# Two graph message-passing layers with normalised rows and gathered neighbour links

A Trainium2 kernel in raw Bass, and a series of changes to it. Each change is traced through the code, then its result is given.

The kernel runs two graph layers over blocks of 1024 nodes, eight rows per partition, with four more gathered link rows for each partition. The sync queue loads blocks into a ring of `X` slots and stores results, the gpsimd queue gathers link rows, the vector engine takes statistics and builds selection matrices, the scalar engine takes roots and applies the normalised ReLU, and the tensor engine transposes, aggregates and multiplies into eight PSUM banks. Layer 0 is unrolled from step `-GATHER_AHEAD` to just before `NB + LAG[0]`, with `beside` spreading the building of the link tables over its steps; layer 1 loops over a ring of nine slots. The vector and scalar engines work some blocks ahead of the current step, and counted semaphores such as `st_ready`, `sd_ready` and `norm_ready` order the engines block by block. After layer 0 each engine goes through `either` into `fast()` or `general()`.

## The inputs

The reference program's inputs, by name, type and shape:

~~~text
x: float32 [100000, 128]
src: int32 [125000]
dst: int32 [125000]
L0_gnn_W_self: float32 [128, 128]
L0_gnn_b_self: float32 [128]
L0_gnn_W_neigh: float32 [128, 128]
L0_gnn_b_neigh: float32 [128]
~~~

## The kernel

This version passes the check below. Parts that the changes do not touch are left out, as marked.

~~~python
from contextlib import ExitStack
import concourse.bass as bass
from concourse import mybir
f32 = mybir.dt.float32
bf16 = mybir.dt.bfloat16
i32 = mybir.dt.int32
ALU = mybir.AluOpType
ACT = mybir.ActivationFunctionType
AX = mybir.AxisListType
P = 128
D = 128
BT = 8
GT = 4
PAIRS = BT // 2
ROWS = BT + PAIRS
XW = 132
SLOTS = 64
RING = (10, 9)
EARLY = 6
HR = (2, 3)
HT = 5
BANKS = 5
LOT = (5, 3)
LAG = (3, 1)
MID = 7
GATHER_AHEAD = 6
STATS_AHEAD = 4
ROOT_AHEAD = 3
SHIFT_AHEAD = 2
EPS = 1e-5
SHIFT = 17
SAMPLE = 8
WIN = 208
LOOKED = 200
def padded_sizes(n, e):
    nodes = -(-n // (BT * P)) * (BT * P)
    edges = -(-e // P) * P
    assert edges - e <= nodes - n
    return nodes, edges, edges - e
def window_sizes(edges):
    per = -(-edges // (SAMPLE * P))
    return per, -(-(SAMPLE * P * per + WIN) // WIN) * WIN
def gnn(nc, x, src, dst, w_self, b_self, w_neigh, b_neigh, samples, pairs, out, loops):
    N, E = x.shape[0], src.shape[0]
    assert N < 1 << SHIFT and N % (BT * P) == 0 and dst.shape[0] == E + 1
    NB = N // (BT * P)
    NT = NB * BT
    ITERS = [(NB - GATHER_AHEAD - 1) // r for r in RING]
    ER = P
    EC = E // ER
    assert ER * EC == E
    TP = 112
    TB = NT // TP
    assert TP * TB == NT
    PER, REACH = window_sizes(E)
    LAST_SAMPLE = float(P * PER - 1)
    GROUP_BLOCKS = TP // BT
    COLS = GROUP_BLOCKS * PAIRS
    CHECKS = 8
    CUTS = (0, 6, 12)
    PRODUCTS = ((0, 1), (1, 2), (0, 2), (1, 0), (2, 1), (2, 0))
    LOOKUPS = (range(0, 2), range(2, TB))
    BEGIN = {2: 3, 3: 17, 4: 31, 5: 45, 6: 58}
    assert all(BEGIN[g] + 13 <= (GROUP_BLOCKS * g // LOT[0] - 1) * LOT[0] + LOT[0] - 1 - GATHER_AHEAD for g in BEGIN)
    COUNT_AT, SUM_AT, READ_AT = 74, 78, 80
    RUNS_AT = 84
    NO_LINK = float(1 << 26)
    TOP = float(P << SHIFT)
    NG = N // P
    def first(i, n):
        return isinstance(i, int) and i < n
    def place(l, turn, off):
        return turn * RING[l] + off, off % RING[l], turn + off // RING[l] + 1
    def there(l, turn, off):
        return not isinstance(turn, int) or 0 <= turn * RING[l] + off < NB
    def schedule(l, eng, step):
        if l == 0:
            for off in range(-GATHER_AHEAD, NB + LAG[0]):
                step(0, off)
            return
        for off in range(-GATHER_AHEAD, RING[l]):
            step(0, off)
        with eng.Fori(1, ITERS[l]) as turn:
            for off in range(RING[l]):
                step(turn, off)
        for off in range(ITERS[l] * RING[l], NB + LAG[0]):
            step(0, off)
    def group_of(i):
        return min(i, NB - 1) // GROUP_BLOCKS
    def joins_at(k):
        return 1 if k == 2 else next((g for g in BEGIN if BEGIN[g] + 11 == k), None)
    def table_parts(table, banks):
        for k, (b0, b1) in enumerate(((0, 4), (4, TB))):
            for a in range(2):
                q = slice(SLOTS * a, SLOTS * a + SLOTS)
                yield (table[q, TP // 2 * b0:TP // 2 * b1].rearrange("p (b t) -> p b t", b=b1 - b0),
                       banks[k][q, 0:TP * (b1 - b0)].rearrange("p (b t a) -> p b t a", b=b1 - b0, a=2)[:, :, :, a])
# ... lines 98 to 103 left out
    x1_table = nc.dram_tensor("x1_table", (N, XW), f32, kind="Internal").ap()
    sum_out = nc.dram_tensor("sum_out", (N, XW), f32, kind="Internal").ap()
    sum_in = nc.dram_tensor("sum_in", (N, XW), f32, kind="Internal").ap()
    ctx = ExitStack()
    with ctx:
        def sb(name, shape, dt=f32):
            return ctx.enter_context(nc.sbuf_tensor(name, shape, dt))
        def ps(name, shape):
            return ctx.enter_context(nc.psum_tensor(name, shape, f32))
        def sem(name):
            return ctx.enter_context(nc.semaphore(name))
# ... lines 115 to 127 left out
        parts1 = sb("parts1", [P, BT], bf16)
        es = sb("es", [ER, EC], i32)
        ed = sb("ed", [ER, EC], i32)
        S8 = sb("S8", [P, PER + 1], i32)
        S8f = sb("S8f", [P, PER + 1])
# ... lines 133 to 155 left out
        SRC = sb("SRC", [P, NT // 2 + max(LOT) * PAIRS], i32)
        DL = sb("DL", [P, NT // 2])
        DISL = sb("DISL", [P, NT // 2])
        SLOT = ROWS * XW
        X = sb("X", [P, max(RING), SLOT])
# ... lines 161 to 165 left out
        IDX = sb("IDX", [P, max(RING), PAIRS], i32)
        ST = sb("ST", [P, max(RING), ROWS, 3])
# ... lines 168 to 172 left out
        HW = [HR[l] * ROWS * D for l in range(2)]
        H = [work[:, 0:HW[l]].rearrange("p (a b c) -> p a b c", a=HR[l], b=ROWS) for l in range(2)]
        SW = [HR[l] * PAIRS * P for l in range(2)]
        SEL = [work[:, HW[l]:HW[l] + SW[l]].rearrange("p (a b c) -> p a b c", a=HR[l], b=PAIRS) for l in range(2)]
# ... lines 177 to 182 left out
        Y = [area[:, 0:HR[l] * BT * (XW, D)[l]].rearrange("p (a b) -> p a b", a=HR[l]) for l in range(2)]
        PADDED = -(-EC // P) * P
# ... lines 185 to 197 left out
        def own(l, s):
            w = (D, XW)[l]
            return X[:, s, 0:BT * w].rearrange("p (j d) -> p j d", j=BT)
        def got(s):
            return X[:, s, BT * XW:ROWS * XW].rearrange("p (k d) -> p k d", k=PAIRS)
        def row(l, s, r):
            return own(l, s)[:, r, 0:D] if r < BT else got(s)[:, r - BT, 0:D]
        def made(l, y):
            return Y[l][:, y, :].rearrange("p (j d) -> p j d", j=BT)
# ... lines 207 to 224 left out
        def out0(off, g):
            return p_O[(2 * off + g) % BANKS]
        outs1 = ((p_O[0], p_O[2]), (p_O[3], p_O[4]), p_T)
        banks_dis = (p_O[1], p_c)
        def found(b):
            bank, at = (p_T[0], b) if b in LOOKUPS[0] else (p_O[(b - 2) // 4], (b - 2) % 4)
            return bank[0:TP, (PER + 1) * at:(PER + 1) * (at + 1)]
        def turned(g):
            return p_c[:, TP:2 * TP]
        def product(m):
            return p_O[3 + m // 4][:, P * (m % 4):P * (m % 4) + P]
# ... lines 236 to 287 left out
        prod_ready = [sem(f"products_ready{g}") for g in range(2)]
        prod_used = [sem(f"products_used{g}") for g in range(2)]
        agg_ready = sem("aggregate_ready")
        s_runs = sem("link_counts_ready")
        s_roots = sem("link_count_roots")
        s_dis2 = sem("link_dis_doubled")
        s_disT = sem("link_dis_in_psum")
        s_disl = sem("link_dis_ready")
        used = dict(idx=(0, 1, 3), got=(0, 2, 3, 4), old=(0, 1, 3), var=(0, 2, 3), sd=(0, 2, 3), msg=(0, 1, 2, 3),
                    diag=(0, 1, 2, 3), keys=(0, 1, 2, 3), same=(0, 1, 3), sum=(0, 1, 3), new=range(5),
# ... lines 298 to 304 left out
        def _(sp):
# ... lines 306 to 309 left out
            sp.dma_start(brow[0:1, 1, :], b_neigh.rearrange("(a n) -> a n", a=1)).then_inc(s_w, 16)
            sp.dma_start(es[:, :], src.rearrange("(r c) -> r c", c=EC)).then_inc(s_edges, 16)
            sp.dma_start(ed[:, :], dst[0:E].rearrange("(r c) -> r c", c=EC)).then_inc(s_edges, 16)
            sp.dma_start(en[:, :], dst[1:E + 1].rearrange("(r c) -> r c", c=EC)).then_inc(s_edges, 16)
            def load(l, turn, off):
                i, s, _ = place(l, turn, off)
                source, w = ((x, D), (x1_table, XW))[l]
                sp.dma_start(X[:, s, 0:BT * w],
                             source[bass.ds(i * (BT * P), BT * P), :].rearrange("(p j) d -> p (j d)", p=P)
                             ).then_inc(x_loaded[s], 16)
# ... lines 320 to 322 left out
                sp.dma_start(target[bass.ds(i * (BT * P), BT * P), :].rearrange("(p j) d -> p (j d)", p=P),
                             Y[l][:, off % HR[l], 0:BT * w]).then_inc(stored[l][off % HR[l]], 16)
            def step(l, turn, off):
                old = off - LAG[l]
                if not there(l, turn, old):
                    return
                sp.wait_ge(y_ready[l], place(l, turn, old)[0] + 1)
                if there(l, turn, old + RING[l]):
                    load(l, turn, old + RING[l])
                store(l, turn, old)
            for s in range(EARLY):
                load(0, 0, s)
            sp.wait_ge(s_bpart, 3)
            sp.wait_ge(s_blank, 1)
            for k in range(3):
                sp.dma_start(bias3[k:k + 1, :], bpart[0:1, k, :, :].rearrange("p a b -> p (a b)")
                             ).then_inc(s_bias, 16)
            sp.wait_ge(s_found, 2)
            sp.wait_ge(s_facts, 2)
            sp.wait_ge(s_digits, 2 * len(CUTS))
            for s in range(EARLY, RING[0]):
                load(0, 0, s)
            schedule(0, sp, lambda turn, off: step(0, turn, off))
            for s in range(HR[0]):
                sp.wait_ge(stored[0][s], 16 * len(range(s, NB, HR[0])))
            def fast():
                for s in range(RING[1]):
                    load(1, 0, s)
                schedule(1, sp, lambda turn, off: step(1, turn, off))
                for s in range(HR[1]):
                    sp.wait_ge(stored[1][s], 16 * len(range(s, NB, HR[1])))
            def general():
                sp.wait_ge(g_clean, 1)
                for k, table in enumerate((sum_out, sum_in)):
                    with sp.Fori(0, NB) as i:
                        sp.dma_start(table[bass.ds(i * (BT * P), BT * P), :].rearrange("(p j) d -> p (j d)", p=P),
                                     g_zero).then_inc(g_zeroed, 16)
                    sp.wait_ge(g_zeroed, 16 * NB * (k + 1))
                for r, source, sums, target, w in ((2, x, sum_out, x1_table, XW), (4, x1_table, sum_in, out, D)):
                    sp.wait_ge(gs["put"][r - 1], 16 * EC)
                    def tile(n, r0):
                        v = D if r == 2 else XW
                        if not first(n, 1):
                            sp.wait_ge(gs["put"][r], 16 * n)
                        sp.dma_start(g_rows[:, 0:v], source[bass.ds(r0, P), 0:v]).then_inc(gs["got"][r], 16)
                        sp.dma_start(g_own, sums[bass.ds(r0, P), :]).then_inc(gs["got"][r], 16)
                        sp.dma_start(g_in, sum_in[bass.ds(r0, P), :]).then_inc(gs["got"][r], 16)
                        sp.wait_ge(gs["new"][r], n + 1)
                        sp.dma_start(target[bass.ds(r0, P), :], g_y[:, 0:w]).then_inc(gs["put"][r], 16)
                    tile(0, 0)
                    with sp.Fori(1, NG) as n:
                        tile(n, n * P)
                    sp.wait_ge(gs["put"][r], 16 * NG)
            either(sp, fast, general)
        @block.gpsimd
        def _(pool):
            nc.gpsimd.iota(starts, pattern=[[P, NT]], base=0, channel_multiplier=0,
                           allow_small_or_imprecise_dtypes=True).then_inc(s_const, 1)
            nc.gpsimd.iota(start[:, :], pattern=[[P * TP, TB]], base=0, channel_multiplier=P,
                           allow_small_or_imprecise_dtypes=True).then_inc(s_const, 1)
            nc.gpsimd.iota(S8f[:, PER:PER + 1], pattern=[[0, 1]], base=0, channel_multiplier=PER,
# ... lines 384 to 388 left out
            nc.gpsimd.iota(iota_n[:, :], pattern=[[1, P]], base=0, channel_multiplier=0,
                           allow_small_or_imprecise_dtypes=True).then_inc(s_const, 1)
            nc.gpsimd.iota(fillrow[:, :], pattern=[[BT * P, NB], [2, PAIRS]], base=0, channel_multiplier=BT,
                           allow_small_or_imprecise_dtypes=True).then_inc(s_const, 1)
            def window(b):
# ... lines 394 to 397 left out
            for b in LOOKUPS[0]:
                window(b)
            pool.wait_ge(s_ptr, len(LOOKUPS))
            for b in range(len(LOOKUPS[0]), TB):
                window(b)
# ... lines 403 to 455 left out
            def fast():
                for s in range(HR[0]):
                    pool.wait_ge(stored[0][s], 16 * len(range(s, NB, HR[0])))
                stage(1, 0, 0)
                schedule(1, pool, lambda turn, off: step(1, turn, off))
            def general():
                pool.wait_ge(g_zeroed, 16 * 2 * NB)
                for r, table, sums in ((0, x, sum_out), (1, None, sum_in), (3, x1_table, sum_in)):
                    if r == 3:
                        pool.wait_ge(gs["put"][2], 16 * NG)
                    def lot(c):
                        pool.wait_ge(gs["idx"][r], c + 1)
                        pool.sem_inc(idx_seen[0], 1)
                        if table is not None:
                            w = D if r == 0 else XW
                            nc.gpsimd.indirect_dma_start(
                                g_rows[0:ER, 0:w], None, table,
                                bass.IndirectOffsetOnAxis(ap=g_idx[0:ER, 1:2], axis=0)).then_inc(gs["got"][r], 16)
                        if not first(c, 1):
                            pool.wait_ge(gs["put"][r], 16 * c)
                            pool.sem_inc(idx_seen[0], 1)
                        nc.gpsimd.indirect_dma_start(
                            g_acc[0:ER, :], None, sums,
                            bass.IndirectOffsetOnAxis(ap=g_idx[0:ER, 0:1], axis=0)).then_inc(gs["old"][r], 16)
                        pool.wait_ge(gs["new"][r], c + 1)
                        pool.sem_inc(idx_seen[0], 1)
                        nc.gpsimd.indirect_dma_start(
                            sums, bass.IndirectOffsetOnAxis(ap=g_idx[0:ER, 0:1], axis=0),
                            g_new[0:ER, :], None).then_inc(gs["put"][r], 16)
                    lot(0)
                    with pool.Fori(1, EC) as c:
                        lot(c)
                    pool.wait_ge(gs["put"][r], 16 * EC)
            either(pool, fast, general)
        @block.scalar
        def _(act):
            def digit(n):
                act.wait_ge(s_part, n + 1)
                nc.scalar.activation(digits[:, n // 3, n % 3, 0:EC], part[:, n % 2, :], ACT.Copy, bias=1.0
                                     ).then_inc(s_digits, 1)
            def take_codes(g):
# ... lines 497 to 509 left out
            take_codes(0)
            for n in range(2, 2 * len(CUTS)):
                digit(n)
            def root(l, turn, off):
                i, s, _ = place(l, turn, off)
                act.wait_ge(st_ready[l], i + 1)
                nc.scalar.activation(sd[:, s, :], ST[:, s, :, 2], ACT.Sqrt, bias=eps[:, 0:1], scale=1.0 / D
                                     ).then_inc(sd_ready[l], 1)
            def normalise(l, turn, off, rows):
                i, s, _ = place(l, turn, off)
                y = off % HR[l]
                if rows[0] == 0:
                    act.wait_ge(norm_ready[l], i + 1)
                    if not first(i, HR[l]):
                        act.wait_ge((aT_ps, agg_ready)[l], i - HR[l] + 1)
                        if l == 1:
                            act.wait_ge(y_ready[1], i - HR[1] + 1)
                for r in rows:
                    o = H[l][:, y, r, :]
                    if l == 1 and r < BT:
                        o = outs1[y][r % 2][:, P * (r // 2):P * (r // 2) + P]
                    last = nc.scalar.activation(o, row(l, s, r), ACT.Relu,
                                                bias=shift[:, s, r:r + 1], scale=scale[:, s, r:r + 1])
                    if r in (BT - 1, ROWS - 2):
                        last.then_inc(h_ready[l], 1)
            def spill_h(turn, off, g):
                i, _, _ = place(0, turn, off)
                act.wait_ge(hT_ps, 2 * i + g + 1)
                if not first(i, HT):
                    act.wait_ge(prod_ready[g], i - HT + 1)
                nc.scalar.copy(hT[:, off % HT, g, :], p_T[g][:, :]).then_inc(hT_sb, 1)
            def spill_a(turn, off, g):
                i, _, _ = place(0, turn, off)
                act.wait_ge(aT_ps, i + 1)
                nc.scalar.copy(aT[:, off % 2, g, :], p_T[g][:, :]).then_inc(aT_sb, 1)
            def root_degrees(turn, off):
                i, _, _ = place(0, turn, off)
                act.wait_ge(counts_read, i + 1)
                nc.scalar.activation(sdeg[:, off % HT, :], p_c[:, 0:BT], ACT.Sqrt).then_inc(sdeg_ready, 1)
            def step0(turn, off):
                if there(0, turn, off + ROOT_AHEAD):
                    root(0, turn, off + ROOT_AHEAD)
                if there(0, turn, off):
                    spill_h(turn, off, 0)
                    spill_h(turn, off, 1)
                if there(0, turn, off - 1):
                    root_degrees(turn, off - 1)
                if there(0, turn, off + 1):
                    normalise(0, turn, off + 1, range(0, MID))
                if joins_at(off) is not None:
                    take_codes(joins_at(off))
                if off == RUNS_AT + 4:
                    act.wait_ge(s_runs, 1)
                    nc.scalar.activation(roots[:, :, :], upto[:, :, :], ACT.Sqrt, bias=ones[0:TP, 0:1]).then_inc(s_roots, 1)
                if there(0, turn, off):
                    spill_a(turn, off, 0)
                    spill_a(turn, off, 1)
                if there(0, turn, off + 1):
                    normalise(0, turn, off + 1, range(MID, ROWS - 1))
            def step1(turn, off):
                if there(1, turn, off + ROOT_AHEAD):
                    root(1, turn, off + ROOT_AHEAD)
                if there(1, turn, off + 1):
                    normalise(1, turn, off + 1, range(0, ROWS - 1))
            schedule(0, act, step0)
            act.wait_ge(s_disT, 1)
            for o, i in table_parts(DISL, banks_dis):
                last = nc.scalar.copy(o, i)
            last.then_inc(s_disl, 1)
            def fast():
                schedule(1, act, step1)
            def general():
                for r, n in ((0, EC), (2, NG), (3, EC)):
                    def root_of(c):
                        act.wait_ge(gs["var"][r], c + 1)
                        nc.scalar.activation(g_sd, g_mv[:, 1:2], ACT.Sqrt, bias=eps[:, 0:1]).then_inc(gs["sd"][r], 1)
                        if r == 2:
                            act.wait_ge(gs["diag"][r], c + 1)
                            nc.scalar.activation(g_c[:, 2:3], g_c[:, 1:2], ACT.Sqrt).then_inc(gs["keys"][r], 1)
                    root_of(0)
                    with act.Fori(1, n) as c:
                        root_of(c)
            either(act, fast, general)
        @block.tensor
        def _(pe):
# ... lines 595 to 604 left out
            pe.wait_ge(s_hot, 1)
            for b in range(TB):
                last = nc.tensor.matmul(found(b), hot[:, TP * b:TP * b + TP], S8f[:, :], start=True, stop=True)
                if b in (LOOKUPS[0][-1], TB - 1):
                    last.then_inc(s_found, 1)
            turn_codes(0)
            pe.wait_ge(s_facts, 2)
            pe.wait_ge(s_digits, 2 * len(CUTS))
            pairs_of = [(facts[:, 0, :], None), (facts[:, 1, :], facts[:, 2, :])]
            pairs_of += [(digits[:, 0, f, :], digits[:, 1, g, :]) for f, g in PRODUCTS]
            for m, (left, right) in enumerate(pairs_of):
                for c in range(0, PADDED, P):
                    other = ones3[:, :] if right is None else right[:, c:c + P]
                    last = nc.tensor.matmul(product(m), left[:, c:c + P], other, start=(c == 0), stop=(c == PADDED - P))
            last.then_inc(s_prod, 1)
            pe.wait_ge(s_wcopied, 1)
            pe.wait_ge(s_bias, 48)
            def transpose_h(turn, off, g):
                i, _, _ = place(0, turn, off)
                if not first(i, 1):
                    pe.wait_ge(aT_sb, 2 * i + g - 1)
                for j in range(GT):
                    last = nc.tensor.matmul(p_T[g][:, P * j:P * j + P], H[0][:, off % HR[0], 2 * j + g, :], ident[:, :],
                                            start=(j == 0), stop=False, is_transpose=True, skip_group_check=True)
                last.then_inc(hT_ps, 1)
# ... lines 630 to 661 left out
            def neighbours(turn, off, g):
                i, _, _ = place(0, turn, off)
                back, used = divmod(g + 1, 2)
                if not first(i, 3 - back):
                    pe.wait_ge(prod_used[used], i - 2 + back)
                if off == 1 and g == 1:
                    pe.wait_ge(s_prod_read, 1)
# ... lines 669 to 684 left out
            def step0(turn, off):
                this, last, before = (there(0, turn, off - k) for k in range(3))
                if this:
                    pe.wait_ge(h_ready[0], 2 * place(0, turn, off)[0] + 1)
                    transpose_h(turn, off, 0)
                    transpose_h(turn, off, 1)
                if last:
                    neighbours(turn, off - 1, 0)
                if before:
                    selves(turn, off - 2, 0)
                if this:
                    aggregate(turn, off)
                if last:
                    neighbours(turn, off - 1, 1)
                if off == NB:
                    pe.wait_ge(s_dis2, 1)
                    pe.wait_ge(prod_used[1], NB - 2)
                    pe.wait_ge(sdeg_ready, NB)
                    for b in range(TB):
                        c = TP * (b % 4)
                        turned_dis = nc.tensor.transpose(banks_dis[b // 4][:, c:c + TP],
                                                         dis2[:, b, :, :].rearrange("p a b -> p (a b)"), ident[0:TP, 0:TP])
                    turned_dis.then_inc(s_disT, 1)
                if before:
                    selves(turn, off - 2, 1)
            def step1(turn, off):
                i, _, _ = place(1, turn, off)
                p = off % HR[1]
                if not there(1, turn, off):
                    return
                pe.wait_ge(h_ready[1], 2 * i + 2)
                pe.wait_ge(row_ready[1], i + 1)
                pe.wait_ge(sel_ready[1], i + 1)
                for j in range(GT):
                    for g in range(2):
                        q = slice(SLOTS * g, SLOTS * g + SLOTS)
                        last = nc.tensor.matmul(outs1[p][g][:, P * j:P * j + P], SEL[1][q, p, j, :], H[1][q, p, BT + j, :],
                                                start=False, stop=(j == GT - 1), skip_group_check=True)
                last.then_inc(agg_ready, 1)
            schedule(0, pe, step0)
            def fast():
                schedule(1, pe, step1)
            def general():
                for g in range(2):
                    pe.wait_ge(prod_used[g], NB)
                pe.wait_ge(s_disl, 1)
                nc.tensor.matmul(p_n[0][:, 0:2 * D], ones[0:1, :], brow[0:1, :, :].rearrange("p a b -> p (a b)"),
                                 start=True, stop=True).then_inc(g_ord, 1)
                for r in (0, 1, 3):
                    def lot(c):
                        pe.wait_ge(gs["diag"][r], c + 1)
                        nc.tensor.matmul(p_c[0:ER, 0:ER], ones[0:ER, 0:ER], g_diag[0:ER, 0:ER],
                                         start=True, stop=True).then_inc(gs["keys"][r], 1)
                        pe.wait_ge(gs["same"][r], c + 1)
                        pe.wait_ge(gs["msg"][r], c + 1)
                        nc.tensor.matmul(p_s[0][0:ER, 0:XW], g_same[0:ER, 0:ER], g_msg[0:ER, :],
                                         start=True, stop=True).then_inc(gs["sum"][r], 1)
                    if r == 0:
                        pe.wait_ge(g_ord, 2)
                    lot(0)
                    with pe.Fori(1, EC) as c:
                        lot(c)
                    if r != 1:
                        continue
                    def tile(n):
                        pe.wait_ge(gs["msg"][2], n + 1)
                        nc.tensor.transpose(p_T[0][:, 0:P], g_h, ident[:, :])
                        nc.tensor.transpose(p_T[1][:, 0:P], g_own[:, 0:D], ident[:, :]).then_inc(gs["tT"][2], 1)
                        pe.wait_ge(gs["tS"][2], n + 1)
                        nc.tensor.matmul(p_s[0][:, 0:D], g_hT, wsT[:, :], start=True, stop=True)
                        nc.tensor.matmul(p_s[1][:, 0:D], g_aT, wnT[:, :], start=True, stop=True
                                         ).then_inc(gs["prod"][2], 1)
                    tile(0)
                    with pe.Fori(1, NG) as n:
                        tile(n)
            either(pe, fast, general)
        @block.vector
        def _(dve):
            steps = [0, None]
            V = nc.vector
            def wait_steps(step=None):
                step = steps[0] if step is None else step
                dve.wait_ge(s_dve, step if steps[1] is None else steps[1] + step)
            def counted(ins):
                steps[0] += 1
                ins.then_inc(s_dve, 1)
                return steps[0]
            def done(ins):
                wait_steps(counted(ins))
            V.memset(ones3[:, :], 1.0)
            V.memset(of_edges[:, :, EC:PADDED], 0.0).then_inc(s_facts, 1)
            dve.wait_ge(s_samples, 16)
            V.tensor_copy(S8f[:, 0:PER], S8[:, 0:PER])
# ... lines 778 to 805 left out
            def compare_edges():
                V.tensor_tensor(facts[:, 0, 0:EC], ed[:, :], en[:, :], ALU.is_gt)
                V.tensor_tensor(facts[:, 1, 0:EC], ed[:, :], en[:, :], ALU.not_equal)
                V.tensor_tensor(facts[:, 2, 0:EC], ed[:, :], es[:, :], ALU.is_equal).then_inc(s_facts, 1)
            def marks(b):
                w = win[:, b, :].rearrange("p (n k) -> p n k", k=2)
# ... lines 812 to 865 left out
            def count_full():
                done(V.tensor_scalar(cnt_in[:, :], codes[:, :, SLOTS - 1], 1.0, None, ALU.is_ge))
                done(V.tensor_reduce(rowsum[0:TP, 2:3], cnt_in[:, :], AX.X, ALU.add))
# ... lines 869 to 887 left out
            def links_of(part_of):
# ... lines 889 to 905 left out
                if part_of == 6:
                    V.tensor_copy(dis2[:, :, :, :], again[:, :, :].rearrange("p b (a n) -> p b a n", a=1
                                                                             ).to_broadcast([TP, TB, 2, SLOTS])).then_inc(s_dis2, 1)
            def beside(k):
                for g, at in BEGIN.items():
                    r = k - at
                    if r == 0:
                        marks(g)
                    if r == 1:
                        code_links(g)
                    if 2 <= r < 10:
                        draw(g, r - 2)
                    if r == 10:
                        double(g)
                    if r == 13:
                        decode(g)
                if k == -4:
                    marks(1)
                if k == -3:
                    code_links(1)
                    draw(1, 0)
                if -2 <= k <= 0:
                    draw(1, 2 * k + 5)
                    draw(1, 2 * k + 6)
                if k == 1:
                    draw(1, 7)
                    double(1)
                if k == 3:
                    decode(1)
                if k == -1:
                    read_products()
                if k == 4:
                    add_products()
                if k == 0:
                    for s in range(HR[0]):
                        V.memset(made(0, s)[:, :, D:XW], 0.0)
                if k == COUNT_AT:
                    count_full()
                if k == COUNT_AT + 1:
                    cut_sums()
                if k == SUM_AT:
                    read_totals()
                if k == SUM_AT + 1:
                    judge()
                if k >= RUNS_AT:
                    links_of(k - RUNS_AT)
# ... lines 952 to 978 left out
            split_bias()
            def stats(l, turn, off):
                i, s, uses = place(l, turn, off)
                if l == 1:
                    uses = uses + len(range(s, NB, RING[0]))
                dve.wait_ge(x_loaded[s], uses * 16)
                for r in range(0, ROWS, 2):
                    if r == BT:
                        dve.wait_ge(gathered[s], uses * (16 * PAIRS))
                    pair = own(l, s)[:, r:r + 2, 0:D] if r < BT else got(s)[:, r - BT:r - BT + 2, 0:D]
                    last = V.bn_stats(ST[:, s, r:r + 2, :].rearrange("p r k -> p (r k)"),
                                      pair.rearrange("p r c -> p c r"))
                last.then_inc(st_ready[l], 1)
            def inverse(l, turn, off):
                i, s, _ = place(l, turn, off)
                dve.wait_ge(sd_ready[l], i + 1)
                V.reciprocal((scale, rstd)[l][:, s, :], sd[:, s, :]).then_inc(inverted[l], 1)
            def select(l, turn, off):
                i, s, _ = place(l, turn, off)
                if not first(i, HR[l]):
                    dve.wait_ge((aT_ps, agg_ready)[l], i - HR[l] + 1)
                if l == 0:
                    dve.wait_ge(s_tab, group_of(i) + 1)
                V.tensor_tensor(SEL[l][:, off % HR[l], :, :],
                                iota_n[:, :].rearrange("p (a n) -> p a n", a=1).to_broadcast([P, PAIRS, P]),
                                DL[:, bass.ds(i * PAIRS, PAIRS)].rearrange("p (a n) -> p a n", n=1).to_broadcast([P, PAIRS, P]),
                                ALU.is_equal).then_inc(sel_ready[l], 1)
            def factors(turn, off):
                i, s, _ = place(1, turn, off)
                V.tensor_tensor(factor[:, s, 0:BT], own(1, s)[:, :, D], own(1, s)[:, :, D], ALU.mult)
                V.tensor_tensor(factor[:, s, BT:ROWS], got(s)[:, :, D],
                                DISL[:, bass.ds(i * PAIRS, PAIRS)], ALU.mult).then_inc(factored, 1)
            def scales1(turn, off):
                i, s, _ = place(1, turn, off)
                dve.wait_ge(factored, i + 1)
                dve.wait_ge(inverted[1], i + 1)
                V.tensor_tensor(scale[:, s, :], rstd[:, s, :], factor[:, s, :], ALU.mult).then_inc(scale_made, 1)
            def shifts(l, turn, off):
                i, s, _ = place(l, turn, off)
                dve.wait_ge((inverted[0], scale_made)[l], i + 1)
                V.scalar_tensor_tensor(shift[:, s, :], ST[:, s, :, 1], -1.0, scale[:, s, :], ALU.mult, ALU.mult
                                       ).then_inc(norm_ready[l], 1)
            def scaled(turn, off, g):
                i, _, _ = place(0, turn, off)
                dve.wait_ge(counts_read, i + 1)
                dve.wait_ge(n_ready[g], i + 1)
                bank = out0(off, g)[:, :].rearrange("p (a b) -> p a b", a=GT)
                V.tensor_tensor(bank, bank, rc[:, off % 2, g:BT:2].rearrange("p (a b) -> p a b", b=1).to_broadcast([P, GT, P]),
                                ALU.mult).then_inc(n_scaled[g], 1)
            def added(turn, off, g):
                i, s, _ = place(0, turn, off)
                y = off % HR[0]
                if g == 0 and not first(i, HR[0]):
                    dve.wait_ge(stored[0][y], stores_before(0, turn, off) * 16)
                dve.wait_ge(prod_ready[g], i + 1)
                V.tensor_tensor(made(0, y)[:, g:BT:2, 0:D], out0(off, g)[:, :].rearrange("p (a b) -> p a b", a=GT),
                                own(0, s)[:, g:BT:2, 0:D], ALU.add).then_inc(prod_used[g], 1)
            def dis(turn, off):
                i, s, _ = place(0, turn, off)
                dve.wait_ge(sdeg_ready, i + 1)
                V.reciprocal(made(0, off % HR[0])[:, :, D], sdeg[:, off % HT, :]).then_inc(y_ready[0], 1)
            def stores_before(l, turn, off):
                return turn * (RING[l] // HR[l]) + off // HR[l]
            def inverse_counts(turn, off):
                i, _, _ = place(0, turn, off)
                dve.wait_ge(aT_ps, i + 1)
                V.reciprocal(rc[:, off % 2, :], p_c[:, 0:BT]).then_inc(counts_read, 1)
            def scale_row(turn, off):
                i, s, _ = place(1, turn, off)
                r = ROWS - 1
                dve.wait_ge(norm_ready[1], i + 1)
                if not first(i, HR[1]):
                    dve.wait_ge(agg_ready, i - HR[1] + 1)
                V.tensor_scalar(H[1][:, off % HR[1], r, :], row(1, s, r), scale[:, s, r:r + 1], shift[:, s, r:r + 1],
                                ALU.mult, ALU.add).then_inc(row_scaled[1], 1)
            def relu_row(turn, off):
                i, _, _ = place(1, turn, off)
                h = H[1][:, off % HR[1], ROWS - 1, :]
                dve.wait_ge(row_scaled[1], i + 1)
                V.tensor_scalar(h, h, 0.0, None, ALU.max).then_inc(row_ready[1], 1)
            def finish1(turn, off, g):
                i, s, _ = place(1, turn, off)
                y = off % HR[1]
                if g == 0:
                    if first(i, HR[1]):
                        for k in range(HR[0]):
                            dve.wait_ge(stored[0][k], 16 * len(range(k, NB, HR[0])))
                    else:
                        dve.wait_ge(stored[1][y], stores_before(1, turn, off) * 16)
                    dve.wait_ge(agg_ready, i + 1)
                last = V.scalar_tensor_tensor(made(1, y)[:, g:BT:2, :], outs1[y][g][:, :].rearrange("p (a b) -> p a b", a=GT),
                                              0.0, own(1, s)[:, g:BT:2, 0:D], ALU.max, ALU.add)
                if g == 1:
                    last.then_inc(y_ready[1], 1)
            def step0(turn, off):
                this, last, before = (there(0, turn, off - k) for k in range(1, 4))
                if last:
                    scaled(turn, off - 2, 1)
                if before:
                    added(turn, off - 3, 0)
                if this:
                    inverse_counts(turn, off - 1)
                beside(off)
                if there(0, turn, off + STATS_AHEAD):
                    stats(0, turn, off + STATS_AHEAD)
                if before:
                    added(turn, off - 3, 1)
                    dis(turn, off - 3)
                if there(0, turn, off + SHIFT_AHEAD):
                    shifts(0, turn, off + SHIFT_AHEAD)
                if this:
                    scaled(turn, off - 1, 0)
                if there(0, turn, off + 1):
                    select(0, turn, off + 1)
                if there(0, turn, off + ROOT_AHEAD):
                    inverse(0, turn, off + ROOT_AHEAD)
            def step1(turn, off):
                if there(1, turn, off + 1):
                    scale_row(turn, off + 1)
                if there(1, turn, off + SHIFT_AHEAD):
                    scales1(turn, off + SHIFT_AHEAD)
                if there(1, turn, off + STATS_AHEAD):
                    stats(1, turn, off + STATS_AHEAD)
                if there(1, turn, off + 1):
                    relu_row(turn, off + 1)
                if there(1, turn, off + ROOT_AHEAD):
                    factors(turn, off + ROOT_AHEAD)
                if there(1, turn, off - 1):
                    finish1(turn, off - 1, 0)
                if there(1, turn, off + SHIFT_AHEAD):
                    shifts(1, turn, off + SHIFT_AHEAD)
                if there(1, turn, off + 1):
                    select(1, turn, off + 1)
                if there(1, turn, off - 1):
                    finish1(turn, off - 1, 1)
                if there(1, turn, off + ROOT_AHEAD):
                    inverse(1, turn, off + ROOT_AHEAD)
            schedule(0, dve, step0)
            def fast():
                dve.wait_ge(s_disl, 1)
                schedule(1, dve, step1)
            def general():
                order = [0, None]
                g_place, g_tile = part[:, 0, :], part[:, 1, :]
                def then(ins):
                    order[0] += 1
                    ins.then_inc(g_ord, 1)
                    dve.wait_ge(g_ord, order[0] if order[1] is None else order[1] + order[0])
                dve.wait_ge(g_ord, 1)
                order[0] = 1
                for nodes in (es, ed):
                    then(V.tensor_scalar(g_place, nodes[:, :], P - 1, 3, ALU.bitwise_and, ALU.logical_shift_left))
                    then(V.tensor_scalar(g_tile, nodes[:, :], 7, BT - 1, ALU.arith_shift_right, ALU.bitwise_and))
                    then(V.tensor_tensor(g_place, g_place, g_tile, ALU.add))
                    then(V.tensor_scalar(nodes[:, :], nodes[:, :], (1 << SHIFT) - BT * P, None, ALU.bitwise_and))
# ... lines 1134 to 1138 left out
                def norm(r, c, rows, by):
                    V_ = slice(0, rows)
# ... lines 1141 to 1147 left out
                def lot(r, c):
# ... lines 1149 to 1158 left out
                    if r != 1:
                        dve.wait_ge(gs["got"][r], 16 * c + 16)
                        norm(r, c, ER, 1.0 if r == 0 else g_rows[0:ER, D:D + 1])
                        then(V.tensor_copy(g_msg[0:ER, 0:D], g_h[0:ER, :]))
                    V.memset(g_msg[0:ER, D:D + 1], 0.0 if r == 3 else 1.0).then_inc(gs["msg"][r], 1)
                    dve.wait_ge(gs["old"][r], 16 * c + 16)
                    dve.wait_ge(gs["sum"][r], c + 1)
# ... lines 1166 to 1168 left out
                def tile(r, n):
# ... lines 1170 to 1180 left out
                    V.tensor_copy(g_hT, p_T[0][:, 0:P])
                    V.tensor_copy(g_aT, p_T[1][:, 0:P]).then_inc(gs["tS"][r], 1)
                    dve.wait_ge(gs["prod"][r], n + 1)
                    then(V.tensor_scalar(g_t1, g_bn, g_own[:, D:D + 1], None, ALU.mult))
# ... lines 1185 to 1205 left out
_INS = ['x', 'src', 'dst', 'L0_gnn_W_self', 'L0_gnn_b_self', 'L0_gnn_W_neigh', 'L0_gnn_b_neigh', 'samples', 'pairs']
def kernel(**inputs):
# ... lines 1208 to 1229 left out
    for name in _INS:
        a = _np.ascontiguousarray(laid[name] if name in laid else inputs[name])
        arrays[f"in_{name}"] = a
        args.append(nc.dram_tensor(f"in_{name}", a.shape, mybir.dt.from_np(a.dtype), kind="ExternalInput").ap())
    out = nc.dram_tensor("out_x", arrays["in_x"].shape, f32, kind="ExternalOutput").ap()
# ... lines 1235 to 1239 left out
~~~

## The check

Each version is built for the chip and then run in the instruction-level simulator with its race detector on. The run must end, and the outputs must be finite and agree with the reference within bounds. A version can fail by a data race (a PSUM bank conflict among them), a semaphore race, a deadlock, NaN or inf, wrong values, a read of memory that it has not written, or a refusal by the build. The simulator fills memory that was never written with NaN and refuses most reads of bytes that still belong to an earlier tile.

## Change 1, to the kernel above

This one passes the check and is taken as given; a later change starts from it.

~~~diff
--- before.py
+++ after.py
@@ -725,9 +725,6 @@
             def fast():
                 schedule(1, pe, step1)
             def general():
-                for g in range(2):
-                    pe.wait_ge(prod_used[g], NB)
-                pe.wait_ge(s_disl, 1)
                 nc.tensor.matmul(p_n[0][:, 0:2 * D], ones[0:1, :], brow[0:1, :, :].rearrange("p a b -> p (a b)"),
                                  start=True, stop=True).then_inc(g_ord, 1)
                 for r in (0, 1, 3):
~~~

## Change 2, to the kernel above

~~~diff
--- before.py
+++ after.py
@@ -1095,24 +1095,23 @@
             def step1(turn, off):
                 if there(1, turn, off + 1):
                     scale_row(turn, off + 1)
-                if there(1, turn, off + SHIFT_AHEAD):
-                    scales1(turn, off + SHIFT_AHEAD)
-                if there(1, turn, off + STATS_AHEAD):
-                    stats(1, turn, off + STATS_AHEAD)
+                if there(1, turn, off + 3):
+                    stats(1, turn, off + 3)
                 if there(1, turn, off + 1):
                     relu_row(turn, off + 1)
-                if there(1, turn, off + ROOT_AHEAD):
-                    factors(turn, off + ROOT_AHEAD)
+                if there(1, turn, off + 2):
+                    factors(turn, off + 2)
+                    inverse(1, turn, off + 2)
                 if there(1, turn, off - 1):
                     finish1(turn, off - 1, 0)
+                if there(1, turn, off + 2):
+                    scales1(turn, off + 2)
                 if there(1, turn, off + SHIFT_AHEAD):
                     shifts(1, turn, off + SHIFT_AHEAD)
                 if there(1, turn, off + 1):
                     select(1, turn, off + 1)
                 if there(1, turn, off - 1):
                     finish1(turn, off - 1, 1)
-                if there(1, turn, off + ROOT_AHEAD):
-                    inverse(1, turn, off + ROOT_AHEAD)
             schedule(0, dve, step0)
             def fast():
                 dve.wait_ge(s_disl, 1)
~~~

The change reorders the vector engine's `step1`, running `stats` three blocks ahead and `factors`, `inverse` and `scales1` two blocks ahead. Two things are to be checked: whether the waits through `st_ready[1]`, `sd_ready[1]` and `norm_ready[1]` form no cycle with the scalar engine's `root` and `normalise`, and whether `factors` and `inverse` of a block both precede the `scales1` that waits on `factored` and `inverted[1]`.

The scalar engine's step `off` opens with `root` of block `off + 3`, which waits for `st_ready[1]` at `off + 4`. The vector engine raises it in `stats(1, turn, off + 3)`, in its step `off` behind only `scale_row` of block `off + 1`, whose `norm_ready[1]` count came from `shifts` a step earlier and whose `agg_ready` wait asks for block `off - 2`. `inverse(1, turn, off + 2)` waits for `sd_ready[1]` at `off + 3`, from the `root` that opens scalar step `off - 1`. Before that root stands `normalise` of block `off - 1`: its `shifts` ran in vector step `off - 3`, and with `HR[1]` 3 its `y_ready[1]` wait asks only for block `off - 4`. Apart from `root`, which waits on `stats` of the same step, every wait between the two engines points to an earlier step, so no cycle forms.

`factors` and `inverse` of block `off + 2` stand before `finish1(turn, off - 1, 0)`, and `scales1` of that block after it. Each raises its semaphore once per block, so both reach the `off + 3` that `scales1` awaits. The slot's data was already awaited by `stats` of block `off + 2` one step back. `shifts` follows and waits for `scale_made` at `off + 3`.

Verdict: it passes the check.

Result: the version passed the check.

## Change 3, on top of change 2

~~~diff
--- before.py
+++ after.py
@@ -27,6 +27,7 @@
 STATS_AHEAD = 4
 ROOT_AHEAD = 3
 SHIFT_AHEAD = 2
+START_AHEAD = (1, 1, 1, 1, 2, 2, 2, 3, 3, 3)
 EPS = 1e-5
 SHIFT = 17
 SAMPLE = 8
@@ -73,6 +74,8 @@
         return turn * RING[l] + off, off % RING[l], turn + off // RING[l] + 1
     def there(l, turn, off):
         return not isinstance(turn, int) or 0 <= turn * RING[l] + off < NB
+    def due(k, ahead):
+        return [i for i in range(NB) if i - min(ahead, (START_AHEAD + (ahead,) * NB)[i]) == k]
     def schedule(l, eng, step):
         if l == 0:
             for off in range(-GATHER_AHEAD, NB + LAG[0]):
@@ -547,13 +550,18 @@
                 act.wait_ge(counts_read, i + 1)
                 nc.scalar.activation(sdeg[:, off % HT, :], p_c[:, 0:BT], ACT.Sqrt).then_inc(sdeg_ready, 1)
             def step0(turn, off):
-                if there(0, turn, off + ROOT_AHEAD):
-                    root(0, turn, off + ROOT_AHEAD)
+                starting = off < len(START_AHEAD)
+                if not starting:
+                    for i in due(off, ROOT_AHEAD):
+                        root(0, turn, i)
                 if there(0, turn, off):
                     spill_h(turn, off, 0)
                     spill_h(turn, off, 1)
                 if there(0, turn, off - 1):
                     root_degrees(turn, off - 1)
+                if starting:
+                    for i in due(off, ROOT_AHEAD):
+                        root(0, turn, i)
                 if there(0, turn, off + 1):
                     normalise(0, turn, off + 1, range(0, MID))
                 if joins_at(off) is not None:
@@ -567,8 +575,8 @@
                 if there(0, turn, off + 1):
                     normalise(0, turn, off + 1, range(MID, ROWS - 1))
             def step1(turn, off):
-                if there(1, turn, off + ROOT_AHEAD):
-                    root(1, turn, off + ROOT_AHEAD)
+                if there(1, turn, off + 2):
+                    root(1, turn, off + 2)
                 if there(1, turn, off + 1):
                     normalise(1, turn, off + 1, range(0, ROWS - 1))
             schedule(0, act, step0)
@@ -1078,20 +1086,28 @@
                     added(turn, off - 3, 0)
                 if this:
                     inverse_counts(turn, off - 1)
-                beside(off)
-                if there(0, turn, off + STATS_AHEAD):
-                    stats(0, turn, off + STATS_AHEAD)
+                starting = off < len(START_AHEAD)
+                if not starting:
+                    beside(off)
+                for i in due(off, STATS_AHEAD):
+                    stats(0, turn, i)
                 if before:
                     added(turn, off - 3, 1)
                     dis(turn, off - 3)
-                if there(0, turn, off + SHIFT_AHEAD):
-                    shifts(0, turn, off + SHIFT_AHEAD)
+                if starting:
+                    for i in due(off, ROOT_AHEAD):
+                        inverse(0, turn, i)
+                for i in due(off, SHIFT_AHEAD):
+                    shifts(0, turn, i)
                 if this:
                     scaled(turn, off - 1, 0)
                 if there(0, turn, off + 1):
                     select(0, turn, off + 1)
-                if there(0, turn, off + ROOT_AHEAD):
-                    inverse(0, turn, off + ROOT_AHEAD)
+                if starting:
+                    beside(off)
+                else:
+                    for i in due(off, ROOT_AHEAD):
+                        inverse(0, turn, i)
             def step1(turn, off):
                 if there(1, turn, off + 1):
                     scale_row(turn, off + 1)
~~~

The change shortens the first blocks' lead through `START_AHEAD`, moves `beside`, `inverse` and `root` within the starting steps, and issues layer 1's `root` two blocks ahead. Two things are to be checked: whether `inverse`, waiting on `sd_ready[0]`, forms no cycle with the `spill_h` and `root_degrees` placed before `root`, and whether `beside` runs before everything that needs its results, such as the wait on `s_prod_read`.

In a starting step the scalar engine runs `spill_h` of block `off`, `root_degrees` of `off - 1`, then `root`. The transposes behind `hT_ps` need `h_ready[0]` and `aT_sb` from scalar step `off - 1`; `neighbours` ahead of them waits for `prod_used[0]` at `off - 3`, raised in vector step `off - 1`. `counts_read` at `off` comes from `inverse_counts(turn, off - 1)`, issued before `inverse` in the same vector step. `due` places blocks 0 to 9 at steps -1, 0, 1, 2, 2, 3, 4, 4, 5, 6 for `stats`, `root` and `inverse` alike, and `stats` precedes `inverse`. Nothing before `root` waits on the `inverse` it feeds. In layer 1, `root` of block `off + 2` opens scalar step `off`, after its `stats` in vector step `off - 1` and behind `normalise` of block `off`, whose `norm_ready[1]` and `y_ready[1]` counts come from vector step `off - 2`.

`beside` now closes steps below 10. `read_products` is called at `k == -1`, while `s_prod_read` is awaited in `neighbours` at `off == 1 and g == 1`, tensor step 2. The `made(0, s)` memset of step 0 precedes the first `dis`, in step 3. `decode(1)`, in step 3, precedes `select` of block 14, in step 13.

Verdict: it passes the check.

Result: the version passed the check.

## Change 4, on top of change 1

~~~diff
--- before.py
+++ after.py
@@ -573,7 +573,7 @@
                     normalise(1, turn, off + 1, range(0, ROWS - 1))
             schedule(0, act, step0)
             act.wait_ge(s_disT, 1)
-            for o, i in table_parts(DISL, banks_dis):
+            for o, i in table_parts(DISL, p_T):
                 last = nc.scalar.copy(o, i)
             last.then_inc(s_disl, 1)
             def fast():
~~~

The change makes the scalar engine fill `DISL` from the banks `p_T` instead of `banks_dis`. Two things are to be checked: whether the banks read through `table_parts` hold the transposes of `dis2` that `s_disT` announces, and whether every tensor-engine write to `p_T` is ordered before those copies or after them.

At `off == NB` the tensor engine transposes `dis2` into `banks_dis[b // 4][:, c:c + TP]`, where `banks_dis` is `(p_O[1], p_c)`, and the last transpose raises `s_disT`. The changed loop hands `p_T` to `table_parts`, so the copies read from the first 448 columns of `p_T[0]` and the first `TP * (TB - 4)` of `p_T[1]`, every second column on each half of the partitions. `transpose_h` filled all 512 columns of each from `H[0]` for block `NB - 1`, and `spill_a` took that block's aggregate from them. `DISL` therefore receives initialised feature data.

From tensor step `NB` on, `this` is false, so no `transpose_h` or `aggregate` follows, and `s_disT` places the copies after the earlier ones. In `fast()`, `p_T` returns as `outs1[2]`, first written by the scalar engine's own later `normalise` of block 2; the tensor engine waits on `h_ready[1]` behind it. The order holds and only the contents are wrong.

`s_disl` still rises. `factors` multiplies `got(s)[:, :, D]` by these numbers, `scales1` puts them into rows `BT` to `ROWS - 1` of `scale`, the matmul with `SEL[1]` sums the rows of `H[1]` scaled by them, and `finish1` emits wrong outputs.

Verdict: it gives wrong values.

Result: the version gave wrong values.

~~~text
output 0 (100000, 128): relative error 1.005e-01 (under 2e-2 is asked for); farthest at (41086, 114): 14.020431518554688 for 4.4439239501953125
~~~

## Change 5, on top of change 3

~~~diff
--- before.py
+++ after.py
@@ -559,9 +559,6 @@
                     spill_h(turn, off, 1)
                 if there(0, turn, off - 1):
                     root_degrees(turn, off - 1)
-                if starting:
-                    for i in due(off, ROOT_AHEAD):
-                        root(0, turn, i)
                 if there(0, turn, off + 1):
                     normalise(0, turn, off + 1, range(0, MID))
                 if joins_at(off) is not None:
~~~

The change removes the scalar engine's `root` calls from the steps of layer 0 in which `starting` is true. Two things are to be checked: whether every block for which `inverse` waits on `sd_ready[0]` has a `root` that writes its slot of `sd` and raises that semaphore, and whether the scalar engine's waits on `norm_ready[0]` in `normalise` depend on no `root` later in its own order.

`starting` is `off < len(START_AHEAD)`, that is `off < 10`, and the vector engine's starting steps still call `inverse` for every block in `due(off, ROOT_AHEAD)`. Those steps cover blocks 0 to 12: block 0 falls due at step -1 and block 12 at step 9. The scalar engine's remaining `root` stands under `if not starting:`, so its first call is for block 13, at step 10. Blocks 0 to 12 have no `root`: nothing writes their roots into `sd` or adds their counts to `sd_ready[0]`.

At step -1 the vector engine passes `stats` of block 0 and reaches `inverse` of block 0, which waits for `sd_ready[0]` at 1. `shifts` of block 0, the call that raises `norm_ready[0]` to 1, is next in its queue. The scalar engine at step -1 reaches `normalise(0, turn, off + 1, range(0, MID))` for block 0, which waits for `norm_ready[0]` at 1. The only calls that raise `sd_ready[0]` lie behind that wait, eleven steps later. Each engine waits for an increment queued behind the other's wait, so both stop. The unwritten `sd` slots are a second fault, never reached because the wait precedes the read.

Verdict: it deadlocks.

Result: the version deadlocked.

~~~text
DeadlockException: Deadlock detected!
simulate(): machine quiescent with 40 timeline(s) still parked — deadlock:
  core 0 I-13117: parked on SemWait { wait: SyncWait { sync_type: semaphore, id: 165, ant_name: Some("sd_ready0"), wait_mode: sem_ge_imm, wait_value: Some(1), wait_reg: None }, receive_overhead_ns: 7 }
  core 0 I-13119: parked on DeviceAcquire { device: Engine { engine: DVE, component: WAIT_STAGE }, role: OTHER, parts: DeviceParts { mask: 65535, mode: 0 } }
  core 0 I-13121: parked on DeviceAcquire { device: Engine { engine: DVE, component: WAIT_STAGE }, role: OTHER, parts: DeviceParts { mask: 65535, mode: 0 } }
  core 0 I-13122: parked on DeviceAcquire { device: Engine { engine: DVE, component: WAIT_STAGE }, role: OTHER, parts: DeviceParts { mask: 65535, mode: 0 } }
[cut]
~~~
